# Loading the edge targets as contiguous group rows, transposing them on TensorE, and re-laying the start-up scratch and base computation around them

A Trainium2 kernel in raw Bass, reviewed for correctness before it was run.

## The reference

~~~python
import numpy as np
import jax
import jax.numpy as jnp
def _softmax(x, axis=-1):
    return jax.nn.softmax(x, axis=axis)
def _gelu(x):
    return jax.nn.gelu(x, approximate=True)
def _silu(x):
    return jax.nn.silu(x)
def _sigmoid(x):
    return jax.nn.sigmoid(x)
def _layernorm(x, axis=-1, eps=1e-05):
    m = jnp.mean(x, axis=axis, keepdims=True)
    v = jnp.var(x, axis=axis, keepdims=True)
    return (x - m) / jnp.sqrt(v + eps)
def _scatter_add(tgt, idx, src, axis=0):
    return tgt.at[idx].add(src)
def _segment_sum(src, seg, n):
    return jax.ops.segment_sum(src, seg, n)
kernel_name = 'mk_gnn_preln_d1_gnn_r8_5a7bb6'
def setup_inputs(seed: int=0):
    np.random.seed(seed)
    _w = jnp.asarray
    def _rec_inputs():
        import jax
        import jax.numpy as jnp
        _gk = jax.random.key(seed)
        x = 0.0001712 + 1 * jax.random.normal(jax.random.fold_in(_gk, 1), (12500, 16), jnp.float32)
        src = jax.random.randint(jax.random.fold_in(_gk, 2), (400000,), 0, 12500, jnp.int32)
        dst = jax.random.randint(jax.random.fold_in(_gk, 3), (400000,), 0, 12500, jnp.int32)
        _o = jnp.argsort(dst, stable=True)
        src = src[_o]
        dst = dst[_o]
        edge_attr_8 = 0.000714719 + 1.00021 * jax.random.normal(jax.random.fold_in(_gk, 11), (400000, 8), jnp.float32)
        return (x, src, dst, edge_attr_8)
    x, src, dst, edge_attr_8 = _rec_inputs()
    def _L0_gnn_setup():
        import jax, jax.numpy as jnp
        import numpy as np
        N_NODES = 6250
        N_EDGES = 50000
        D = 16
        E_FEAT = 8
        N_LAYERS = 3
        BN_EPS = 1e-05
        def _nnconv(x, src, dst, edge_attr, ew, eb, rw, rb):
            W = (edge_attr @ ew + eb).reshape(edge_attr.shape[0], x.shape[1], rw.shape[1])
            xj = x[src]
            msg = jnp.einsum('ei,eio->eo', xj, W)
            agg = jax.ops.segment_sum(msg, dst, num_segments=x.shape[0])
            return agg + x @ rw + rb
        def _batchnorm(x, gamma, beta):
            mean = jnp.mean(x, axis=0)
            var = jnp.mean(jnp.square(x - mean), axis=0)
            return (x - mean) * jax.lax.rsqrt(var + BN_EPS) * gamma + beta
        key = jax.random.key(seed)
        ks = jax.random.split(key, 12)
        x = jax.random.normal(ks[0], (N_NODES, D), dtype=jnp.float32)
        edge_index = jax.random.randint(ks[1], (2, N_EDGES), 0, N_NODES, dtype=jnp.int64)
        edge_attr = jax.random.normal(ks[2], (N_EDGES, E_FEAT), dtype=jnp.float32)
        s = 0.1
        edge_w = jax.random.normal(ks[3], (N_LAYERS, E_FEAT, D * D), dtype=jnp.float32) * s
        edge_b = jax.random.normal(ks[4], (N_LAYERS, D * D), dtype=jnp.float32) * s
        root_w = jax.random.normal(ks[5], (N_LAYERS, D, D), dtype=jnp.float32) * s
        root_b = jax.random.normal(ks[6], (N_LAYERS, D), dtype=jnp.float32) * s
        bn_gamma = jnp.ones((N_LAYERS - 1, D), dtype=jnp.float32)
        bn_beta = jnp.zeros((N_LAYERS - 1, D), dtype=jnp.float32)
        pred_w = jax.random.normal(ks[7], (D, D), dtype=jnp.float32) * s
        pred_b = jax.random.normal(ks[8], (D,), dtype=jnp.float32) * s
        return {'x': x, 'edge_index': edge_index, 'edge_attr': edge_attr, 'edge_w': edge_w, 'edge_b': edge_b, 'root_w': root_w, 'root_b': root_b, 'bn_gamma': bn_gamma, 'bn_beta': bn_beta, 'pred_w': pred_w, 'pred_b': pred_b}
    _L0_gnn_all = _L0_gnn_setup()
    _L0_gnn_in = {k: v for k, v in _L0_gnn_all.items() if k in ('edge_w', 'edge_b', 'root_w', 'root_b', 'bn_gamma', 'bn_beta', 'pred_w', 'pred_b')}
    del _L0_gnn_all
    return {'x': x, 'src': src, 'dst': dst, 'edge_attr_8': edge_attr_8, 'L0_gnn_edge_w': _L0_gnn_in['edge_w'], 'L0_gnn_edge_b': _L0_gnn_in['edge_b'], 'L0_gnn_root_w': _L0_gnn_in['root_w'], 'L0_gnn_root_b': _L0_gnn_in['root_b'], 'L0_gnn_bn_gamma': _L0_gnn_in['bn_gamma'], 'L0_gnn_bn_beta': _L0_gnn_in['bn_beta'], 'L0_gnn_pred_w': _L0_gnn_in['pred_w'], 'L0_gnn_pred_b': _L0_gnn_in['pred_b']}
def reference(x, src, dst, edge_attr_8, L0_gnn_edge_w, L0_gnn_edge_b, L0_gnn_root_w, L0_gnn_root_b, L0_gnn_bn_gamma, L0_gnn_bn_beta, L0_gnn_pred_w, L0_gnn_pred_b):
    import jax
    import jax.numpy as jnp
    def _L0_gnn_ref(x, edge_index, edge_attr, edge_w, edge_b, root_w, root_b, bn_gamma, bn_beta, pred_w, pred_b):
        import jax, jax.numpy as jnp
        import numpy as np
        N_NODES = 6250
        N_EDGES = 50000
        D = 16
        E_FEAT = 8
        N_LAYERS = 3
        BN_EPS = 1e-05
        def _nnconv(x, src, dst, edge_attr, ew, eb, rw, rb):
            W = (edge_attr @ ew + eb).reshape(edge_attr.shape[0], x.shape[1], rw.shape[1])
            xj = x[src]
            msg = jnp.einsum('ei,eio->eo', xj, W)
            agg = jax.ops.segment_sum(msg, dst, num_segments=x.shape[0])
            return agg + x @ rw + rb
        def _batchnorm(x, gamma, beta):
            mean = jnp.mean(x, axis=0)
            var = jnp.mean(jnp.square(x - mean), axis=0)
            return (x - mean) * jax.lax.rsqrt(var + BN_EPS) * gamma + beta
        src, dst = (edge_index[0], edge_index[1])
        h = x
        for i in range(N_LAYERS - 1):
            h = _nnconv(h, src, dst, edge_attr, edge_w[i], edge_b[i], root_w[i], root_b[i])
            h = _batchnorm(h, bn_gamma[i], bn_beta[i])
            h = jax.nn.relu(h)
        h = _nnconv(h, src, dst, edge_attr, edge_w[-1], edge_b[-1], root_w[-1], root_b[-1])
        h = jax.nn.relu(h)
        return h @ pred_w + pred_b
    edge_index = jnp.stack([src, dst])
    h = jnp.maximum(_layernorm(x, axis=-1), 0.0)
    x = x + _L0_gnn_ref(h, edge_index, edge_attr_8, L0_gnn_edge_w, L0_gnn_edge_b, L0_gnn_root_w, L0_gnn_root_b, L0_gnn_bn_gamma, L0_gnn_bn_beta, L0_gnn_pred_w, L0_gnn_pred_b)
    return x
_drawn_inputs = setup_inputs
def setup_inputs(seed=0):
    import zlib
    import numpy as np
    out = dict(_drawn_inputs(seed))
    spreads = {'L0_gnn_bn_gamma': (1.0, 0.2), 'L0_gnn_bn_beta': (0.0, 0.1)}
    factors = {'L0_gnn_root_b': 7.314}
    for name, (base, spread) in spreads.items():
        noise = np.random.default_rng([zlib.crc32(name.encode()), seed]).standard_normal(out[name].shape)
        drawn = base * np.exp(spread * noise) if base else spread * noise
        out[name] = jnp.asarray(drawn.astype(out[name].dtype))
    for name, factor in factors.items():
        out[name] = (out[name] * factor).astype(out[name].dtype)
    return out
~~~

## The kernel before

This version passed the check below.

Parts that the change does not touch are left out, as marked.

~~~python
from contextlib import ExitStack
import concourse.bass as bass
from concourse import mybir
P = 128
ALU = mybir.AluOpType
ACT = mybir.ActivationFunctionType
AX_X = mybir.AxisListType.X
F32 = mybir.dt.float32
F32R = mybir.dt.float32r
I16 = mybir.dt.int16
I32 = mybir.dt.int32
U8 = mybir.dt.uint8
TILES = 25
RUN = 5
BLOCKS = TILES // RUN
PICKS = (10, 10, 11, 10)
MOST = max(PICKS)
FOLD = 4
FINE = 28
ROWS = 448
PASSES = 2 * FOLD - 1
BANKS = 4
SLOTS = 5
PAIR = 2
GANG = 4
SPAN = 100
SHIFTS = 4
QUAD = 4
MERGE_AT = 3
SEND_AT = 8
HALF = MOST - 5
KEYS = 3
TURNS = 3
BREATH = 7
TRIPLE = 3
WIN = 32
FAR_WIN = 112
NODE_P = 125
ROOM = 4
SUB = 4
EPS = 1e-5
PARTS_OF_ROWS = (0, 15, 21, 25)
ROOT_AT = 17
NORM_AT = 20
SPREAD_P = 120
CREDIT = SLOTS
def gnn_kernel(nc, x, src, dst, edge_attr, edge_w, edge_b, root_w, root_b, gamma, beta, pred_w, pred_b, out):
    N, D = x.shape
    E, F = edge_attr.shape
    L = edge_w.shape[0]
    FD = F * D
    GE = P * TILES
    G = E // GE
    BODIES = G // SLOTS
    PER = N // NODE_P
    CHUNKS = PER // SUB
    CN = NODE_P * SUB
    NB = G * BLOCKS
    R = -(-NB // GANG)
    QROUNDS = QUAD * BLOCKS // GANG
    FAR = -(-N // FAR_WIN)
# ... lines 62 to 64 left out
    SELW = FINE * D
    HALF_P = P // 2
    PLACES = FINE * ROWS
    assert SELW <= 512 and PLACES >= N and 2 * ROWS == PASSES * P
    table = nc.dram_tensor("node_table", [PLACES, D], F32, kind="Internal").ap()
    keys = nc.dram_tensor("edge_keys", [G, MOST * P], I16, kind="Internal").ap()
    def picks(g):
        return PICKS[g % len(PICKS)]
    def fetches(g):
        return TILES - picks(g)
    def first_pick(g):
        return MOST - picks(g)
    def parts(g):
        return slice(first_pick(g), HALF), slice(HALF, MOST)
    def total(of, k):
        return k // G * sum(map(of, range(G))) + sum(map(of, range(k % G)))
    def picks_before(k):
        return total(picks, k)
    def blocks_of(a, tail=""):
        return a.rearrange(f"(n p j) {tail} -> n p j {tail}", p=P, j=RUN)
    src_b, dst_b, ea_b = blocks_of(src), blocks_of(dst), blocks_of(edge_attr, "f")
    with ExitStack() as ctx:
        def sb(name, shape, dt=F32):
            return ctx.enter_context(nc.sbuf_tensor(name, shape, dt))
        def ps(name, shape):
            return ctx.enter_context(nc.psum_tensor(name, shape, F32))
        def sem(name):
            return ctx.enter_context(nc.semaphore(name))
        idx = [sb(f"idx{u}", [P, TILES - min(PICKS)], I32) for u in range(SLOTS)]
        ea = [sb(f"ea{u}", [P, TILES, F]) for u in range(SLOTS)]
        WIDTH = D + FD
        rows_room = sb("rows_room", [P, PER * D])
        rows = rows_room[0:NODE_P, :].rearrange("p (m d) -> p m d", d=D)
        xbig = sb("xbig", [P, TRIPLE * TILES * WIDTH])
        xw = [xbig[:, i * TILES * WIDTH:(i + 1) * TILES * WIDTH].rearrange("p (a b) -> p a b", b=WIDTH)
              for i in range(TRIPLE)]
# ... lines 101 to 117 left out
        NODES = FOLD * SELW
        nodes_raw, nodes_cut = (xbig[:, i * NODES:(i + 1) * NODES].rearrange("p (k f d) -> p k f d", k=FOLD, d=D)
                                for i in range(2))
        dst_rel = sb("dst_rel", [P, NB, RUN], I16)
        base_i = sb("base_i", [P, R], I32)
        base_f = sb("base_f", [P, R * GANG])
        slide = sb("slide", [P, R])
        merge = [sb(f"merge{i}", [P, SPAN]) for i in range(SHIFTS)]
        far_i = sb("far_i", [P, 1], I32)
        KEYED = MOST * P
        USED = max(PER * D, NODES)
        assert G <= P and KEYED <= HALF * SELW and PER * D <= HALF * SELW
        key16 = key_all[0:G, KEYS - 1, :, :]
        fine_f = spread[0:G, :, :, :].rearrange("p a b c -> p (a b c)")[:, 0:KEYED].rearrange("g (t p) -> g t p", p=P)
        low_at = max(USED + NB * RUN, 2 * NODES)
        src_at = low_at + 3 * R * GANG
        SOURCES = (BLOCKS - BLOCKS // 2) * RUN * P
        assert N + WIN < 1 << 15 and src_at + SOURCES + KEYED <= TRIPLE * TILES * WIDTH
        src_rows = xbig[0:G, src_at:src_at + SOURCES].bitcast(I32)
        by_tile = src_rows.rearrange("g (a p j) -> g a j p", a=SOURCES // (RUN * P), j=RUN)
        place = xbig[0:G, src_at + SOURCES:src_at + SOURCES + KEYED].rearrange("g (t p) -> g t p", p=P)
        dst_at = xbig[:, USED:USED + NB * RUN].rearrange("p (n j) -> p n j", j=RUN)
        low_p = xbig[:, low_at:low_at + NB]
        below_f = xbig[:, low_at:low_at + R * GANG]
        low_d = xbig[0:G, low_at + R * GANG:low_at + R * GANG + NB]
        apart_f = xbig[:, low_at + 2 * R * GANG:low_at + 3 * R * GANG]
        agg = sb("agg", [D, N + FAR_WIN])
        x_nm = xbig[0:NODE_P, 0:PER * D].rearrange("p (m d) -> p m d", d=D)
        stage = [h_room[0:NODE_P, u * SUB * D:(u + 1) * SUB * D].rearrange("p (a b) -> p a b", b=D)
                 for u in range(SLOTS)]
        hT = [sb(f"hT{u}", [D, SUB, NODE_P]) for u in range(SLOTS - ROOM)]
        hT += [h_room[0:D, i * CN:(i + 1) * CN].rearrange("d (a b) -> d a b", b=NODE_P) for i in range(ROOM)]
# ... lines 150 to 163 left out
        LAST_OF_FIRST = L * G - 1 - (L * G - 1) % TRIPLE
        assert CHUNKS * NODE_P <= TILES * WIDTH and LAST_OF_FIRST < L * G - 1
        ENDS = [0, 7, 13, 19, CHUNKS]
# ... lines 167 to 200 left out
        far_col = sb("far_col", [P, 1])
        far_col_i = sb("far_col_i", [P, 1], I32)
        bank = [ps(f"bank{i}", [P, 512]) for i in range(8)]
        QUADS = -(-G // QUAD)
        p_z = [bank[i][:, 0:D + FD] for i in range(PAIR)]
        p_zT = [bank[2][:, i * 2 * SPAN:i * 2 * SPAN + SPAN] for i in range(PAIR)]
        p_zxT = [bank[2][0:D, i * 2 * SPAN + SPAN:(i + 1) * 2 * SPAN] for i in range(PAIR)]
        assert PAIR * 2 * SPAN <= 512
        p_agg = [bank[2][q % GANG * WIN:q % GANG * WIN + D, q // GANG * SPAN:(q // GANG + 1) * SPAN]
                 for q in range(QROUNDS)]
        p_far, p_far_agg = bank[0][0:FAR_WIN, 0:D + FD], bank[1][0:D, 0:FAR_WIN]
        p_farT, p_farxT = bank[2][:, 0:FAR_WIN], bank[2][0:D, FAR_WIN:2 * FAR_WIN]
        p_sel = [bank[3 + i][:, 0:SELW] for i in range(BANKS)]
        p_t = [bank[i][0:NODE_P, 0:SUB * D].rearrange("p (m d) -> p m d", d=D) for i in range(TURNS)]
        WIDE = TILES * F
        assert PAIR * WIDE + FAR_WIN <= 512
        p_ea = [bank[7][:, i * WIDE:(i + 1) * WIDE].rearrange("p (j f) -> p j f", f=F) for i in range(PAIR)]
        p_col = bank[7][:, PAIR * WIDE:PAIR * WIDE + FAR_WIN]
        p_pred = [bank[i][0:NODE_P, :].rearrange("p (m d) -> p m d", d=D) for i in range(len(ENDS) - 1)]
        p_norm = bank[6][0:NODE_P, 0:2 * D]
        p_r = [bank[i][0:D, 0:CN].rearrange("d (m p) -> d m p", m=SUB) for i in range(TURNS, 2 * TURNS)]
        p_root = [bank[TURNS + i // GANG][i % GANG * WIN:i % GANG * WIN + D, 0:CN].rearrange("d (m p) -> d m p", m=SUB)
                  for i in range(2 * GANG)]
        s_const = sem("const_loaded")
        s_dst = sem("dst_loaded")
        s_iota = sem("iota_done")
        s_v = sem("vector_step")
        s_base = sem("base_step")
        s_baseT = sem("base_step_of_tensor")
        s_flag = sem("flag_ready")
        s_ident = sem("ident_ready")
        s_var = sem("variance_ready")
        s_std = sem("std_ready")
        s_rows = sem("rows_ready")
        s_table = sem("table_written")
        s_w = sem("weights_set")
        s_stats = sem("chunk_stats")
        s_bn = sem("norm_ready")
# ... lines 239 to 344 left out
        def _(sp):
            for some in slice(0, SPREAD_P), slice(SPREAD_P, NODE_P):
                sp.dma_start(x_nm[some, :, :], x.rearrange("(p m) d -> p m d", m=PER)[some, :, :]).then_inc(s_x, 16)
            sp.dma_start(w_all[:], edge_w.rearrange("l f (i o) -> (f i) l o", o=D)).then_inc(s_const, 16)
            sp.dma_start(eb_all[:], edge_b.rearrange("l (i o) -> i l o", o=D)).then_inc(s_const, 16)
# ... lines 350 to 353 left out
            sp.dma_start(pw[:], pred_w).then_inc(s_const, 16)
            sp.dma_start(pb[:], pred_b[None, :].to_broadcast([NODE_P, D])).then_inc(s_const, 16)
            def write_table(layer):
                by_node = table[0:N, :].rearrange("(p m) d -> p m d", m=PER)
                if layer == 0:
                    sp.wait_ge(s_rows, 1)
                    for some in slice(0, SPREAD_P), slice(SPREAD_P, NODE_P):
                        sp.dma_start(by_node[some, :, :], rows[some, :, :]).then_inc(s_table, 16)
                else:
                    for k in range(len(PARTS_OF_ROWS) - 1):
                        sp.wait_ge(s_rows, 1 + (layer - 1) * (len(PARTS_OF_ROWS) - 1) + k + 1)
                        here = slice(PARTS_OF_ROWS[k] * SUB, PARTS_OF_ROWS[k + 1] * SUB)
                        sp.dma_start(by_node[:, here, :], rows[:, here, :]).then_inc(s_table, 16)
# ... lines 367 to 375 left out
            def load_far(layer):
                with sp.Fori(0, NB) as n:
                    sp.wait_ge(s_fgo, layer * NB + n + 1)
                    sp.dma_start(far_idx, src_b[bass.ds(n, 1), :, :].rearrange("n p j -> (n p) j")).then_inc(s_fload, 16)
                    sp.dma_start(far_ea, ea_b[bass.ds(n, 1), :, :, :].rearrange("n p j f -> (n p) j f")
                                 ).then_inc(s_fload, 16)
            def load_edges(layer, b, u):
# ... lines 383 to 385 left out
                sp.dma_start(idx[u][:].rearrange("p (a j) -> p a j", j=RUN),
                             src_b[n:n + blocks, :, :].rearrange("a p j -> p a j")).then_inc(s_idx[u], 16)
                sp.dma_start(ea[u][:].rearrange("p (a j) f -> p a (j f)", j=RUN),
                             ea_b[n:n + BLOCKS, :, :, :].rearrange("a p j f -> p a (j f)")).then_inc(s_idx[u], 16)
            def load_keys(layer, b, u):
                sp.wait_ge(s_keyd, 16)
                sp.wait_ge(s_low, (layer * G + b * SLOTS) * 2 + (2 * u + 2 * CREDIT - 2))
                g = b * SLOTS + u
                sp.dma_start(key[u % KEYS][:, first_pick(g):MOST, :].rearrange("p t e -> p (t e)"),
                             keys[g:g + 1, first_pick(g) * P:MOST * P].to_broadcast([P, picks(g) * P])).then_inc(s_key[u], 16)
            AHEAD = 2
            def load_others(layer):
# ... lines 398 to 403 left out
                if layer == L - 1:
                    sp.wait_ge(s_node, (layer * 2 + 1) * CHUNKS + CREDIT)
                    sp.dma_start(last_x, x.rearrange("(p m) d -> p m d", m=PER)).then_inc(s_last_x, 16)
                far = farthest(sp)
                with sp.If(far > WIN - 1):
                    load_far(layer)
                sp.sem_inc(s_mark, 1)
            for u in range(SLOTS):
                load_edges(0, 0, u)
            sp.wait_ge(s_pad, 1)
            sp.dma_start(table[N:PLACES, :], pad[:]).then_inc(s_padw, 16)
            sp.dma_start(dst_at.bitcast(I32)[:, 0:NB // 2, :],
                         dst_b[0:NB // 2, :, :].rearrange("n p j -> p n j")).then_inc(s_dst, 16)
            write_table(0)
            for u in range(AHEAD):
                load_keys(0, 0, u)
            for layer in range(L - 1):
                load_others(layer)
                for u in range(SLOTS):
                    load_edges(layer + 1, 0, u)
                for u in range(AHEAD):
                    load_keys(layer + 1, 0, u)
                write_table(layer + 1)
            load_others(L - 1)
            for k in range(len(ENDS) - 1):
                sp.wait_ge(s_res, k + 1)
                here = slice(ENDS[k] * SUB, ENDS[k + 1] * SUB)
                sp.dma_start(out.rearrange("(p m) d -> p m d", m=PER)[:, here, :], rows[:, here, :]).then_inc(s_out, 16)
            sp.wait_ge(s_out, (len(ENDS) - 1) * 16)
        @block.gpsimd
        def _(pool):
# ... lines 435 to 438 left out
            def gather_far(layer):
                with pool.Fori(0, NB) as n:
                    pool.wait_ge(s_fload, (layer * NB + n) * 32 + 32)
                    apart(pool)
                    for j in range(RUN):
# ... lines 444 to 474 left out
        def _(dve):
            steps = [0]
            def step(ins):
                steps[0] += 1
                ins.then_inc(s_v, 1)
# ... lines 480 to 499 left out
            nc.vector.tensor_copy(p_col, col[:, 0:FAR_WIN]).then_inc(s_col, 1)
            nc.vector.tensor_scalar(ident[:], col[:], row[:, 0:1], None, ALU.is_equal).then_inc(s_ident, 1)
            dve.wait_ge(s_x, 2 * 16)
            step(nc.vector.tensor_reduce(ln_m[:], x_nm, AX_X, ALU.add))
            step(nc.vector.tensor_scalar(ln_m[:], ln_m[:], 1.0 / D, None, ALU.mult))
            ln_mb = ln_m[:].unsqueeze(2).to_broadcast([NODE_P, PER, D])
            step(nc.vector.tensor_tensor(rows, x_nm, ln_mb, ALU.subtract))
            squares = (spread[0:NODE_P, :, :, :].rearrange("p a b c -> p (a b c)")[:, 0:PER * D]
                       .rearrange("p (m d) -> p m d", d=D))
            step(nc.vector.tensor_tensor(squares, rows, rows, ALU.mult))
            nc.vector.tensor_reduce(ln_v[:], squares, AX_X, ALU.add).then_inc(s_var, 1)
            dve.wait_ge(s_std, 1)
            step(nc.vector.reciprocal(ln_r[:], ln_v[:]))
            ln_rb = ln_r[:].unsqueeze(2).to_broadcast([NODE_P, PER, D])
            step(nc.vector.tensor_tensor(rows, rows, ln_rb, ALU.mult))
            nc.vector.tensor_scalar(rows, rows, 0.0, None, ALU.max).then_inc(s_rows, 1)
            dve.wait_ge(s_src, 16)
            spans = [(slice(MOST - 2 * RUN, MOST), by_tile[:, SOURCES // (RUN * P) - 2:, :, :].rearrange("g a j p -> g a j p"), RUN)]
            if MOST > 2 * RUN:
                spans.append((slice(0, MOST - 2 * RUN), by_tile[:, 0:1, 2 * RUN - MOST:, :], MOST - 2 * RUN))
            def cells(of, tiles, j):
                return of[:, tiles, :].rearrange("g (a j) p -> g a j p", j=j)
            for tiles, numbers, j in spans:
                last = nc.vector.tensor_scalar(cells(place.bitcast(I32), tiles, j), numbers, 1.0 / FINE, 0.5 / FINE - 0.5,
                                               ALU.mult, ALU.add)
            step(last)
            step(nc.vector.tensor_scalar(fine_f, place.bitcast(I32), float(FINE), None, ALU.mult))
            for tiles, numbers, j in spans:
                last = nc.vector.tensor_tensor(cells(fine_f, tiles, j), numbers, cells(fine_f, tiles, j), ALU.subtract)
            step(last)
            step(nc.vector.tensor_scalar(fine_f, fine_f, float(FINE), None, ALU.is_ge))
            nc.vector.tensor_tensor(key16, fine_f, place.bitcast(I32), ALU.add).then_inc(s_key16, 1)
            dve.wait_ge(s_key16, 1)
            step(nc.vector.tensor_scalar(place, key16, float(FINE), None, ALU.mult))
            for tiles, numbers, j in spans:
                last = nc.vector.tensor_tensor(cells(fine_f, tiles, j), numbers, cells(place, tiles, j), ALU.subtract)
            last.then_inc(s_finef, 1)
            for c in range(-(-MOST // GANG)):
                some = min(GANG, MOST - c * GANG)
                dve.wait_ge(s_fineT, c + 1)
                nc.vector.tensor_copy(fine[:, :, c * GANG:c * GANG + some].rearrange("p g t -> p t g"),
                                      bank[c][:, 0:some * G].rearrange("p (t g) -> p t g", g=G)).then_inc(s_fine, 1)
            dve.wait_ge(s_dst, 32)
            step(nc.vector.tensor_copy(dst_at, dst_at.bitcast(I32)))
            step(nc.vector.tensor_reduce(low_p, dst_at, AX_X, ALU.min))
            step(nc.vector.memset(ones[:], 1.0))
            dve.sem_inc(s_base, 1)
            dve.wait_ge(s_baseT, 1)
            nc.vector.tensor_reduce(low_c[:, 0:GANG], bank[0][0:G, 0:GANG * P].rearrange("g (c p) -> g c p", p=P), AX_X,
                                    ALU.min)
            step(nc.vector.tensor_reduce(low_c[:, GANG:BLOCKS], bank[2][0:G, 0:P], AX_X, ALU.min))
            for c in range(BLOCKS):
                last = nc.vector.tensor_scalar(low_d[:, c * G:(c + 1) * G], ident[0:G, 0:G], low_c[:, c:c + 1], None,
                                               ALU.mult)
            last.then_inc(s_base, 1)
            dve.wait_ge(s_baseT, 2)
            nc.vector.tensor_copy(base_f[:, 0:GANG * G], bank[1][:, 0:GANG * G])
            step(nc.vector.tensor_copy(base_f[:, GANG * G:NB], bank[2][:, P:P + G]))
            base_4 = base_f[:].rearrange("p (r c) -> p r c", c=GANG)
            apart_4 = apart_f.rearrange("p (r c) -> p r c", c=GANG)
            nc.vector.tensor_copy(base_i[:], base_4[:, :, 0])
            step(nc.vector.tensor_tensor(apart_4, base_4, base_4[:, :, 0:1].to_broadcast([P, R, GANG]), ALU.subtract))
            for c in range(GANG):
                q = slice(c * WIN, (c + 1) * WIN)
                last = nc.vector.tensor_scalar(slide[q, :], apart_4[q, :, c], row[q, 0:1], float(-c * WIN), ALU.add, ALU.add)
            step(last)
            step(nc.vector.tensor_scalar(below_f, apart_f, 0.0, float(WIN), ALU.is_lt, ALU.mult))
            step(nc.vector.tensor_tensor(base_f[:], base_f[:], below_f, ALU.subtract))
            step(nc.vector.tensor_scalar(apart_f, apart_f, float(SPAN - WIN), float(WIN), ALU.is_gt, ALU.mult))
            step(nc.vector.tensor_tensor(base_f[:], base_f[:], apart_f, ALU.subtract))
            step(nc.vector.tensor_tensor(dst_rel[:], dst_at, base_f[:, 0:NB].unsqueeze(2).to_broadcast([P, NB, RUN]),
                                         ALU.subtract))
            nc.vector.tensor_reduce(far_p[:], dst_rel[:].rearrange("p n j -> p (n j)"), AX_X,
                                    ALU.max).then_inc(s_base, 1)
            dve.wait_ge(s_baseT, 3)
            step(nc.vector.tensor_reduce(far_a[0:1, :], bank[0][0:1, 0:P], AX_X, ALU.max))
            nc.vector.tensor_copy(far_i[0:1, :], far_a[0:1, :]).then_inc(s_flag, 1)
            def set_weights(layer):
                nc.vector.tensor_copy(w_now[:], w_all[:, bass.ds(layer, 1), :].rearrange("p l o -> p (l o)"))
                nc.vector.tensor_copy(eb_now[:], eb_all[:, bass.ds(layer, 1), :].rearrange("p l o -> p (l o)"))
                nc.vector.tensor_copy(rw_now[:], rw_all[:, bass.ds(layer, 1), :].rearrange("p l o -> p (l o)")
                                      ).then_inc(s_w, 1)
            def root_sums(layer):
                for c, u, n in node_chunks(dve, layer * 2 * CHUNKS):
                    dve.wait_ge(s_root, n + (1 + CREDIT))
                    nc.vector.tensor_scalar(run_of(c), p_root[c % len(p_root)], rb_all[:, bass.ds(layer, 1)], None,
                                            ALU.add).then_inc(s_node, 1)
                dve.wait_ge(s_node, (layer * 2 + 1) * CHUNKS + CREDIT)
                apart(dve)
            def segments_far(layer):
                with dve.Fori(0, NB) as n:
# ... lines 591 to 593 left out
                    nc.vector.tensor_scalar(far_rel, dst_rel[:, bass.ds(n, 1), :].rearrange("p n j -> p (n j)"),
                                            float(FAR_WIN - WIN), None, ALU.add).then_inc(s_fv, 1)
                    nc.vector.tensor_scalar(far_col[:], base_f[:, bass.ds(n, 1)], float(WIN - FAR_WIN), None,
                                            ALU.add).then_inc(s_fv, 1)
                    dve.wait_ge(s_fload, m0 * 32 + 32)
                    dve.wait_ge(s_fgath, m0 * (16 * RUN) + 16 * RUN)
                    products(x_far, x_far[:, :, 0:D], far_ea).then_inc(s_fprod, 1)
                    with dve.Fori(0, FAR) as w:
                        m = m0 * FAR + w
                        dve.wait_ge(s_fv, done + w * 3 + 2)
                        nc.vector.tensor_scalar(far_rel, far_rel, -float(FAR_WIN), None, ALU.add).then_inc(s_fv, 1)
                        nc.vector.tensor_scalar(far_col[:], far_col[:], float(FAR_WIN), float(N), ALU.add,
                                                ALU.min).then_inc(s_fv, 1)
                        dve.wait_ge(s_fv, done + w * 3 + 4)
                        onehots(far_hot, far_rel).then_inc(s_fhot, 1)
# ... lines 609 to 642 left out
            def compare_targets(layer, b, u):
                k = layer * G + b * SLOTS + u
                if k >= TRIPLE:
                    dve.wait_ge(s_round, summed(k - TRIPLE))
                n = (b * SLOTS + u) * BLOCKS
                onehots(hot[(b * SLOTS + u) % TRIPLE][:], dst_rel[:, n:n + BLOCKS, :].rearrange("p n j -> p (n j)")).then_inc(s_hot, 1)
            def set_masks(layer, b, u):
                k = layer * G + b * SLOTS + u
# ... lines 651 to 659 left out
            def take_picks(layer, b, u, half):
# ... lines 661 to 666 left out
                for t in range(t0, t1):
                    n = before + t - first_pick(k % G)
                    dve.wait_ge(s_pick, n + 1)
                    nc.vector.tensor_tensor(
                        spread[:, t - t0, :, :],
                        mask[k % PAIR][:, t, :].unsqueeze(1).to_broadcast([P, D, FINE]),
                        p_sel[n % BANKS].rearrange("p (d f) -> p d f", d=D), ALU.mult).then_inc(s_taken, 1)
                dve.wait_ge(s_taken, n + 1)
                nc.vector.tensor_reduce(xg[u % SLOTS][:, TILES - MOST + t0:TILES - MOST + t1, :],
                                        spread[:, 0:t1 - t0, :, :], AX_X, ALU.add).then_inc(s_xg, 1)
            def multiply_picked(layer, b, u):
                k = layer * G + b * SLOTS + u
                dve.wait_ge(s_ea, k + 1)
                dve.wait_ge(s_xg, k * 2 + 2)
                if k >= TRIPLE:
                    dve.wait_ge(s_round, summed(k - TRIPLE))
                taken = slice(fetches(k % G), TILES)
                products(xw[k % TRIPLE][:, taken, :], xg[u][:, taken, :], p_ea[k % PAIR][:, taken, :])
# ... lines 685 to 761 left out
            BN_STEPS = 4 + 2 * (len(PARTS_OF_ROWS) - 1)
            for layer in range(L - 1):
# ... lines 764 to 770 left out
                for c, u, n in node_chunks(dve, (layer * 2 + 1) * CHUNKS):
                    nc.vector.bn_stats(bn_s[:, bass.ds(c, 1), :].rearrange("d c s -> d (c s)"),
                                       agg[:, bass.ds(c * CN, CN)]).then_inc(s_stats, 1)
                dve.wait_ge(s_stats, layer * CHUNKS + CHUNKS)
                apart(dve)
                nc.vector.bn_aggr(bn_m[:], bn_s.rearrange("d c s -> d (c s)")).then_inc(s_var, 1)
# ... lines 777 to 783 left out
                nc.vector.tensor_scalar(bn_diag[:, D:2 * D], ident[0:D, 0:D], bn_b[:], None,
                                        ALU.mult).then_inc(s_diag, 1)
                set_weights(layer + 1)
                dve.wait_ge(s_norm, layer + 1)
                scale, shift = (p_norm[:, i * D:(i + 1) * D].unsqueeze(1) for i in range(2))
                for k in range(len(PARTS_OF_ROWS) - 1):
                    dve.wait_ge(s_node, (layer * 2 + 1) * CHUNKS + PARTS_OF_ROWS[k + 1] + CREDIT)
                    here = rows[:, PARTS_OF_ROWS[k] * SUB:PARTS_OF_ROWS[k + 1] * SUB, :]
                    link(nc.vector.tensor_tensor(here, here, scale.to_broadcast(here.shape), ALU.mult))
                    link(nc.vector.tensor_tensor(here, here, shift.to_broadcast(here.shape), ALU.add))
                    nc.vector.tensor_scalar(here, here, 0.0, None, ALU.max).then_inc(s_rows, 1)
                assert taken[0] == BN_STEPS
                compare_targets(layer + 1, 0, 0)
# ... lines 797 to 806 left out
            dve.wait_ge(s_clear, 1)
            for k in range(len(ENDS) - 1):
                for i in strips(k, False):
                    to, of = strip(k, i)
                    nc.vector.tensor_scalar(to, of, 0.0, None, ALU.max).then_inc(s_relu_dve, 1)
                if k:
                    finish(k - 1)
            finish(len(ENDS) - 2)
        @block.scalar
        def _(act):
            act.dma_start(src_rows, src.rearrange("(g e) -> g e", g=G)[:, GE - SOURCES:GE]).then_inc(s_src, 16)
            act.wait_ge(s_var, 1)
            nc.scalar.activation(ln_v[:], ln_v[:], ACT.Sqrt, bias=eps[0:NODE_P, :], scale=1.0 / D).then_inc(s_std, 1)
            act.dma_start(dst_at.bitcast(I32)[:, NB // 2:NB, :],
                          dst_b[NB // 2:NB, :, :].rearrange("n p j -> p n j")).then_inc(s_dst, 16)
            act.wait_ge(s_rows, 1)
            for cb in range(CHUNKS // SLOTS):
                if cb == 1:
                    act.wait_ge(s_key16, 1)
                    act.dma_start(keys, key16.rearrange("g t p -> g (t p)")).then_inc(s_keyd, 16)
                for u in range(SLOTS):
                    c = cb * SLOTS + u
                    nc.scalar.activation(stage[u], rows[:, bass.ds(c * SUB, SUB), :], ACT.Copy).then_inc(s_stage, 1)
                for u in range(SLOTS):
                    c = cb * SLOTS + u
                    act.wait_ge(s_chT, cb * SLOTS + (u + 1))
                    nc.scalar.activation(chunk_of(c), p_r[u % TURNS], ACT.Copy).then_inc(s_first, 1)
            act.wait_ge(s_first, CHUNKS)
            def normed(number, **norm):
                for c, u, n in node_chunks(act, number * CHUNKS):
# ... lines 837 to 855 left out
            def copy_segments_far(layer):
                with act.Fori(0, NB) as n:
                    with act.Fori(0, FAR) as w:
# ... lines 859 to 863 left out
                        nc.scalar.activation(far_zxT, p_farxT, ACT.Copy).then_inc(s_fzT, 1)
            def compare_keys(layer, b, u, half, between=None):
                body = layer * BODIES + b + u // SLOTS
                k = layer * G + b * SLOTS + u
# ... lines 868 to 885 left out
            def copy_picked_rows(layer, b, u):
                k = layer * G + b * SLOTS + u
                act.wait_ge(s_xg, k * 2 + 2)
                if k >= TRIPLE:
                    act.wait_ge(s_round, summed(k - TRIPLE))
                taken = slice(fetches(k % G), TILES)
                nc.scalar.activation(xw[k % TRIPLE][:, taken, 0:D], xg[u][:, taken, :], ACT.Copy).then_inc(s_xc, 1)
            def copy_fetched_rows(layer, b, u):
                k = layer * G + b * SLOTS + u
                landed(act, layer, b * SLOTS + u)
                here = slice(0, fetches(k % G))
                nc.scalar.activation(xw[k % TRIPLE][:, here, 0:D], xg[u][:, here, :], ACT.Copy).then_inc(s_xc, 1)
            def copy_segments(layer):
                for u, half in ((0, 0), (0, 1), (1, 0), (1, 1)):
# ... lines 900 to 929 left out
            act.wait_ge(s_clear, 1)
            for k in range(len(ENDS) - 1):
                for i in strips(k, True):
                    to, of = strip(k, i)
                    nc.scalar.activation(to, of, ACT.Relu).then_inc(s_relu_act, 1)
        @block.tensor
        def _(pe):
            for _ in range(CREDIT):
                pe.sem_inc(s_root, 1)
            pe.wait_ge(s_ident, 1)
            pe.wait_ge(s_finef, 1)
            for c in range(-(-MOST // GANG)):
                for t in range(c * GANG, min(c * GANG + GANG, MOST)):
                    last = nc.tensor.transpose(bank[c][:, t % GANG * G:(t % GANG + 1) * G], fine_f[:, t, :], ident[0:G, 0:G])
                last.then_inc(s_fineT, 1)
            def find_bases():
                pe.wait_ge(s_fine, -(-MOST // GANG))
                pe.wait_ge(s_base, 1)
                for c in range(BLOCKS):
                    to = bank[0][0:G, c * P:(c + 1) * P] if c < GANG else bank[2][0:G, 0:P]
                    last = nc.tensor.transpose(to, low_p[:, c * G:(c + 1) * G], ident[:])
                last.then_inc(s_baseT, 1)
                pe.wait_ge(s_base, 2)
                nc.tensor.matmul(bank[1][:, 0:GANG * G], ones[0:G, :], low_d[:, 0:GANG * G], start=True, stop=True)
                nc.tensor.matmul(bank[2][:, P:P + G], ones[0:G, :], low_d[:, GANG * G:NB], start=True,
                                 stop=True).then_inc(s_baseT, 1)
                pe.wait_ge(s_base, 3)
                nc.tensor.transpose(bank[0][0:1, 0:P], far_p[:], ident[:]).then_inc(s_baseT, 1)
            for cb in range(CHUNKS // SLOTS):
                if cb == CHUNKS // SLOTS - 2:
                    find_bases()
                for u in range(SLOTS):
                    pe.wait_ge(s_stage, cb * SLOTS + (u + 1))
                    if u >= TURNS:
                        pe.wait_ge(s_first, cb * SLOTS + (u - TURNS + 1))
                    for m in range(SUB):
                        last = nc.tensor.transpose(p_r[u % TURNS][:, m, :], stage[u][:, m, :],
                                                   ident[0:NODE_P, 0:NODE_P])
                    last.then_inc(s_chT, 1)
            pe.wait_ge(s_first, CHUNKS)
            def root_products(layer):
                pe.wait_ge(s_w, layer + 1)
                apart(pe)
                for c, u, n in node_chunks(pe, layer * 2 * CHUNKS):
                    pe.wait_ge(s_hT, layer * CHUNKS + c + 1)
                    pe.wait_ge(s_node, max(n - len(p_root) + 1, n - c) + CREDIT)
                    nc.tensor.matmul(p_root[c % len(p_root)], rw_now[:], hT[u][:], start=True, stop=True).then_inc(s_root, 1)
            root_products(0)
            def sum_round(layer, r):
# ... lines 979 to 988 left out
            def segment_sums_far(layer):
                with pe.Fori(0, NB) as n:
                    pe.wait_ge(s_fprod, layer * NB + n + 1)
                    apart(pe)
                    with pe.Fori(0, FAR) as w:
# ... lines 994 to 1000 left out
                        nc.tensor.transpose(p_farT, far_z[:, D:D + FD], ident[0:FAR_WIN, 0:FAR_WIN])
                        nc.tensor.transpose(p_farxT, far_z[:, 0:D], ident[0:FAR_WIN, 0:FAR_WIN]).then_inc(s_fT, 1)
                        pe.wait_ge(s_fzT, m + 1)
                        nc.tensor.matmul(p_far_agg, w_now[:], far_zT, start=True, stop=False)
                        nc.tensor.matmul(p_far_agg, eb_now[:], far_zxT, start=False, stop=True).then_inc(s_fmm, 1)
            def pick(layer, b, u, t):
                k = layer * G + b * SLOTS + u
# ... lines 1008 to 1018 left out
            def transpose_round(layer, r):
                n = layer * R + r
                pe.wait_ge(s_merge, n + 1)
                nc.tensor.matmul(p_zT[n % PAIR], z[r % PAIR][:, D:D + FD], merge[r % SHIFTS][:], start=True, stop=True)
                nc.tensor.matmul(p_zxT[n % PAIR], z[r % PAIR][:, 0:D], merge[r % SHIFTS][:], start=True, stop=True).then_inc(s_T, 1)
            def transpose_rounds(layer, rounds):
                if rounds:
# ... lines 1026 to 1043 left out
            def segment_sums(layer):
                pe.wait_ge(s_nodes, layer + 1)
                apart(pe)
                pe.wait_ge(s_node, (layer * 2 + 1) * CHUNKS + CREDIT)
                apart(pe)
                for t in range(first_pick(0), MOST):
# ... lines 1050 to 1073 left out
            for layer in range(L - 1):
                segment_sums(layer)
                pe.wait_ge(s_sum, layer + 1)
                for c, u, n in node_chunks(pe, (layer * 2 + 1) * CHUNKS):
# ... lines 1078 to 1082 left out
                    if c == NORM_AT:
                        pe.wait_ge(s_diag, layer + 1)
                        nc.tensor.matmul(p_norm, ones[0:D, 0:NODE_P], bn_diag[:], start=True, stop=True).then_inc(s_norm, 1)
                root_products(layer + 1)
            segment_sums(L - 1)
# ... lines 1088 to 1094 left out
def kernel(**inputs):
# ... lines 1096 to 1108 left out
    for name, a in laid.items():
        a = _np.ascontiguousarray(a)
        arrays[f"in_{name}"] = a
        args.append(nc.dram_tensor(f"in_{name}", a.shape, _mybir.dt.from_np(a.dtype), kind="ExternalInput").ap())
    o = nc.dram_tensor("out_x", w["x"].shape, _mybir.dt.float32, kind="ExternalOutput").ap()
# ... lines 1114 to 1117 left out
~~~

## The change

The start-up phase used to fetch `dst` straight into its per-partition layout with short strided runs. It now loads one contiguous 3200-edge row per group, casts it to float, and turns it into `dst_at` with 25 TensorE transposes and seven VectorE copies. Block minima come directly from the rows, so the five `low_p` transposes and one TensorE/VectorE round trip are gone. The scratch views in `xbig` are packed again, and the base matmuls move behind the node-chunk transposes.

~~~diff
--- before.py
+++ after.py
@@ -81,9 +81,9 @@
     def picks_before(k):
         return total(picks, k)
     def blocks_of(a, tail=""):
         return a.rearrange(f"(n p j) {tail} -> n p j {tail}", p=P, j=RUN)
-    src_b, dst_b, ea_b = blocks_of(src), blocks_of(dst), blocks_of(edge_attr, "f")
+    src_b, ea_b = blocks_of(src), blocks_of(edge_attr, "f")
     with ExitStack() as ctx:
         def sb(name, shape, dt=F32):
             return ctx.enter_context(nc.sbuf_tensor(name, shape, dt))
         def ps(name, shape):
@@ -128,17 +128,21 @@
         USED = max(PER * D, NODES)
         assert G <= P and KEYED <= HALF * SELW and PER * D <= HALF * SELW
         key16 = key_all[0:G, KEYS - 1, :, :]
         fine_f = spread[0:G, :, :, :].rearrange("p a b c -> p (a b c)")[:, 0:KEYED].rearrange("g (t p) -> g t p", p=P)
-        low_at = max(USED + NB * RUN, 2 * NODES)
-        src_at = low_at + 3 * R * GANG
+        src_at = USED
         SOURCES = (BLOCKS - BLOCKS // 2) * RUN * P
-        assert N + WIN < 1 << 15 and src_at + SOURCES + KEYED <= TRIPLE * TILES * WIDTH
+        low_at = max(USED + NB * RUN, 2 * NODES, src_at + SOURCES + KEYED)
+        assert N + WIN < 1 << 15
         src_rows = xbig[0:G, src_at:src_at + SOURCES].bitcast(I32)
         by_tile = src_rows.rearrange("g (a p j) -> g a j p", a=SOURCES // (RUN * P), j=RUN)
         place = xbig[0:G, src_at + SOURCES:src_at + SOURCES + KEYED].rearrange("g (t p) -> g t p", p=P)
         dst_at = xbig[:, USED:USED + NB * RUN].rearrange("p (n j) -> p n j", j=RUN)
-        low_p = xbig[:, low_at:low_at + NB]
+        EACH = RUN * BLOCKS
+        rows_at = low_at + 3 * R * GANG
+        dst_rows = xbig[0:G, rows_at:rows_at + EACH * P]
+        dst_by = dst_rows.rearrange("g (a p j) -> g a j p", p=P, j=RUN)
+        assert rows_at + EACH * P <= TRIPLE * TILES * WIDTH and GANG * G <= 512
         below_f = xbig[:, low_at:low_at + R * GANG]
         low_d = xbig[0:G, low_at + R * GANG:low_at + R * GANG + NB]
         apart_f = xbig[:, low_at + 2 * R * GANG:low_at + 3 * R * GANG]
         agg = sb("agg", [D, N + FAR_WIN])
@@ -207,8 +211,10 @@
         p_zxT = [bank[2][0:D, i * 2 * SPAN + SPAN:(i + 1) * 2 * SPAN] for i in range(PAIR)]
         assert PAIR * 2 * SPAN <= 512
         p_agg = [bank[2][q % GANG * WIN:q % GANG * WIN + D, q // GANG * SPAN:(q // GANG + 1) * SPAN]
                  for q in range(QROUNDS)]
+        p_dst = [bank[i][:, 0:GANG * G].rearrange("p (e g) -> p e g", g=G) for i in (6, 0, 1, 2)]
+        DGROUPS = -(-EACH // GANG)
         p_far, p_far_agg = bank[0][0:FAR_WIN, 0:D + FD], bank[1][0:D, 0:FAR_WIN]
         p_farT, p_farxT = bank[2][:, 0:FAR_WIN], bank[2][0:D, FAR_WIN:2 * FAR_WIN]
         p_sel = [bank[3 + i][:, 0:SELW] for i in range(BANKS)]
         p_t = [bank[i][0:NODE_P, 0:SUB * D].rearrange("p (m d) -> p m d", d=D) for i in range(TURNS)]
@@ -225,8 +231,11 @@
         s_dst = sem("dst_loaded")
         s_iota = sem("iota_done")
         s_v = sem("vector_step")
         s_base = sem("base_step")
+        s_dcast = sem("dst_in_float")
+        s_dT = sem("dst_transposed")
+        s_dcopy = sem("dst_copied")
         s_baseT = sem("base_step_of_tensor")
         s_flag = sem("flag_ready")
         s_ident = sem("ident_ready")
         s_var = sem("variance_ready")
@@ -411,10 +420,8 @@
             for u in range(SLOTS):
                 load_edges(0, 0, u)
             sp.wait_ge(s_pad, 1)
             sp.dma_start(table[N:PLACES, :], pad[:]).then_inc(s_padw, 16)
-            sp.dma_start(dst_at.bitcast(I32)[:, 0:NB // 2, :],
-                         dst_b[0:NB // 2, :, :].rearrange("n p j -> p n j")).then_inc(s_dst, 16)
             write_table(0)
             for u in range(AHEAD):
                 load_keys(0, 0, u)
             for layer in range(L - 1):
@@ -512,8 +519,10 @@
             step(nc.vector.reciprocal(ln_r[:], ln_v[:]))
             ln_rb = ln_r[:].unsqueeze(2).to_broadcast([NODE_P, PER, D])
             step(nc.vector.tensor_tensor(rows, rows, ln_rb, ALU.mult))
             nc.vector.tensor_scalar(rows, rows, 0.0, None, ALU.max).then_inc(s_rows, 1)
+            dve.wait_ge(s_dst, 2 * 16)
+            nc.vector.tensor_copy(dst_rows, dst_rows.bitcast(I32)).then_inc(s_dcast, 1)
             dve.wait_ge(s_src, 16)
             spans = [(slice(MOST - 2 * RUN, MOST), by_tile[:, SOURCES // (RUN * P) - 2:, :, :].rearrange("g a j p -> g a j p"), RUN)]
             if MOST > 2 * RUN:
                 spans.append((slice(0, MOST - 2 * RUN), by_tile[:, 0:1, 2 * RUN - MOST:, :], MOST - 2 * RUN))
@@ -533,27 +542,28 @@
             step(nc.vector.tensor_scalar(place, key16, float(FINE), None, ALU.mult))
             for tiles, numbers, j in spans:
                 last = nc.vector.tensor_tensor(cells(fine_f, tiles, j), numbers, cells(place, tiles, j), ALU.subtract)
             last.then_inc(s_finef, 1)
+            nc.vector.memset(ones[:], 1.0)
+            by_edge = dst_at.rearrange("p n j -> p (n j)").rearrange("p (g e) -> p e g", e=EACH)
+            for c in range(DGROUPS):
+                some = min(GANG, EACH - c * GANG)
+                dve.wait_ge(s_dT, c + 1)
+                nc.vector.tensor_copy(by_edge[:, c * GANG:c * GANG + some, :], p_dst[c % len(p_dst)][:, 0:some, :]
+                                      ).then_inc(s_dcopy, 1)
+            dve.wait_ge(s_dcast, 1)
+            step(nc.vector.tensor_reduce(low_c[:], dst_rows.rearrange("g (a e) -> g a e", a=BLOCKS), AX_X, ALU.min))
+            low_by = low_d.rearrange("g (i c) -> g c i", c=BLOCKS)
+            for c in range(BLOCKS):
+                last = nc.vector.tensor_scalar(low_by[:, c, :], ident[0:G, 0:G], low_c[:, c:c + 1], None, ALU.mult)
+            last.then_inc(s_base, 1)
             for c in range(-(-MOST // GANG)):
                 some = min(GANG, MOST - c * GANG)
                 dve.wait_ge(s_fineT, c + 1)
                 nc.vector.tensor_copy(fine[:, :, c * GANG:c * GANG + some].rearrange("p g t -> p t g"),
                                       bank[c][:, 0:some * G].rearrange("p (t g) -> p t g", g=G)).then_inc(s_fine, 1)
-            dve.wait_ge(s_dst, 32)
-            step(nc.vector.tensor_copy(dst_at, dst_at.bitcast(I32)))
-            step(nc.vector.tensor_reduce(low_p, dst_at, AX_X, ALU.min))
-            step(nc.vector.memset(ones[:], 1.0))
-            dve.sem_inc(s_base, 1)
             dve.wait_ge(s_baseT, 1)
-            nc.vector.tensor_reduce(low_c[:, 0:GANG], bank[0][0:G, 0:GANG * P].rearrange("g (c p) -> g c p", p=P), AX_X,
-                                    ALU.min)
-            step(nc.vector.tensor_reduce(low_c[:, GANG:BLOCKS], bank[2][0:G, 0:P], AX_X, ALU.min))
-            for c in range(BLOCKS):
-                last = nc.vector.tensor_scalar(low_d[:, c * G:(c + 1) * G], ident[0:G, 0:G], low_c[:, c:c + 1], None,
-                                               ALU.mult)
-            last.then_inc(s_base, 1)
-            dve.wait_ge(s_baseT, 2)
+            dve.wait_ge(s_dcopy, DGROUPS)
             nc.vector.tensor_copy(base_f[:, 0:GANG * G], bank[1][:, 0:GANG * G])
             step(nc.vector.tensor_copy(base_f[:, GANG * G:NB], bank[2][:, P:P + G]))
             base_4 = base_f[:].rearrange("p (r c) -> p r c", c=GANG)
             apart_4 = apart_f.rearrange("p (r c) -> p r c", c=GANG)
@@ -570,9 +580,9 @@
             step(nc.vector.tensor_tensor(dst_rel[:], dst_at, base_f[:, 0:NB].unsqueeze(2).to_broadcast([P, NB, RUN]),
                                          ALU.subtract))
             nc.vector.tensor_reduce(far_p[:], dst_rel[:].rearrange("p n j -> p (n j)"), AX_X,
                                     ALU.max).then_inc(s_base, 1)
-            dve.wait_ge(s_baseT, 3)
+            dve.wait_ge(s_baseT, 2)
             step(nc.vector.tensor_reduce(far_a[0:1, :], bank[0][0:1, 0:P], AX_X, ALU.max))
             nc.vector.tensor_copy(far_i[0:1, :], far_a[0:1, :]).then_inc(s_flag, 1)
             def set_weights(layer):
                 nc.vector.tensor_copy(w_now[:], w_all[:, bass.ds(layer, 1), :].rearrange("p l o -> p (l o)"))
@@ -814,12 +824,14 @@
             finish(len(ENDS) - 2)
         @block.scalar
         def _(act):
             act.dma_start(src_rows, src.rearrange("(g e) -> g e", g=G)[:, GE - SOURCES:GE]).then_inc(s_src, 16)
+            act.wait_ge(s_x, 2 * 16)
+            for some in slice(0, SPREAD_P), slice(SPREAD_P, G):
+                act.dma_start(dst_rows.bitcast(I32)[some, :], dst.rearrange("(g e) -> g e", g=G)[some, :]
+                              ).then_inc(s_dst, 16)
             act.wait_ge(s_var, 1)
             nc.scalar.activation(ln_v[:], ln_v[:], ACT.Sqrt, bias=eps[0:NODE_P, :], scale=1.0 / D).then_inc(s_std, 1)
-            act.dma_start(dst_at.bitcast(I32)[:, NB // 2:NB, :],
-                          dst_b[NB // 2:NB, :, :].rearrange("n p j -> p n j")).then_inc(s_dst, 16)
             act.wait_ge(s_rows, 1)
             for cb in range(CHUNKS // SLOTS):
                 if cb == 1:
                     act.wait_ge(s_key16, 1)
@@ -936,37 +948,47 @@
         def _(pe):
             for _ in range(CREDIT):
                 pe.sem_inc(s_root, 1)
             pe.wait_ge(s_ident, 1)
-            pe.wait_ge(s_finef, 1)
-            for c in range(-(-MOST // GANG)):
-                for t in range(c * GANG, min(c * GANG + GANG, MOST)):
-                    last = nc.tensor.transpose(bank[c][:, t % GANG * G:(t % GANG + 1) * G], fine_f[:, t, :], ident[0:G, 0:G])
-                last.then_inc(s_fineT, 1)
+            def turn_targets(groups):
+                pe.wait_ge(s_dcast, 1)
+                for c in groups:
+                    if c >= len(p_dst):
+                        pe.wait_ge(s_dcopy, c - len(p_dst) + 1)
+                    for e in range(c * GANG, min(c * GANG + GANG, EACH)):
+                        last = nc.tensor.transpose(p_dst[c % len(p_dst)][:, e % GANG, :], dst_by[:, e // RUN, e % RUN, :],
+                                                   ident[0:G, 0:G])
+                    last.then_inc(s_dT, 1)
+            def turn_fine():
+                pe.wait_ge(s_finef, 1)
+                pe.wait_ge(s_dcopy, DGROUPS)
+                for c in range(-(-MOST // GANG)):
+                    for t in range(c * GANG, min(c * GANG + GANG, MOST)):
+                        last = nc.tensor.transpose(bank[c][:, t % GANG * G:(t % GANG + 1) * G], fine_f[:, t, :],
+                                                   ident[0:G, 0:G])
+                    last.then_inc(s_fineT, 1)
             def find_bases():
                 pe.wait_ge(s_fine, -(-MOST // GANG))
                 pe.wait_ge(s_base, 1)
-                for c in range(BLOCKS):
-                    to = bank[0][0:G, c * P:(c + 1) * P] if c < GANG else bank[2][0:G, 0:P]
-                    last = nc.tensor.transpose(to, low_p[:, c * G:(c + 1) * G], ident[:])
-                last.then_inc(s_baseT, 1)
-                pe.wait_ge(s_base, 2)
                 nc.tensor.matmul(bank[1][:, 0:GANG * G], ones[0:G, :], low_d[:, 0:GANG * G], start=True, stop=True)
                 nc.tensor.matmul(bank[2][:, P:P + G], ones[0:G, :], low_d[:, GANG * G:NB], start=True,
                                  stop=True).then_inc(s_baseT, 1)
-                pe.wait_ge(s_base, 3)
+                pe.wait_ge(s_base, 2)
                 nc.tensor.transpose(bank[0][0:1, 0:P], far_p[:], ident[:]).then_inc(s_baseT, 1)
+            turn_targets(range(len(p_dst)))
             for cb in range(CHUNKS // SLOTS):
-                if cb == CHUNKS // SLOTS - 2:
-                    find_bases()
+                if cb == 2:
+                    turn_targets(range(len(p_dst), DGROUPS))
+                    turn_fine()
                 for u in range(SLOTS):
                     pe.wait_ge(s_stage, cb * SLOTS + (u + 1))
                     if u >= TURNS:
                         pe.wait_ge(s_first, cb * SLOTS + (u - TURNS + 1))
                     for m in range(SUB):
                         last = nc.tensor.transpose(p_r[u % TURNS][:, m, :], stage[u][:, m, :],
                                                    ident[0:NODE_P, 0:NODE_P])
                     last.then_inc(s_chT, 1)
+            find_bases()
             pe.wait_ge(s_first, CHUNKS)
             def root_products(layer):
                 pe.wait_ge(s_w, layer + 1)
                 apart(pe)
~~~

## The check

The check is the build for the chip, then a run in the instruction-level simulator with its race detector on. The run must end, and the outputs must be finite and agree with the reference within bounds. The ways it can end:

A. it passes
B. a data race: two accesses to the same memory (SBUF, PSUM or DRAM) that nothing orders, a PSUM bank conflict among them
C. a semaphore race: a wait that different increments can meet, or an increment or clear that is not ordered with a wait and can change what the wait sees
D. deadlock or hang: instructions wait on each other for ever, whether the build finds the cycle, the simulator stops, or the run times out
E. NaN or inf turns up in an output or on the way
F. wrong values: finite, but they differ from the reference by more than the check allows
G. a read of memory that was never written or still holds another tile's data, or an access out of bounds
H. the build refuses the kernel: no space, an operand or instruction that the hardware rules do not allow, or a check of the builder such as low-precision accumulation
I. the chip stops the program with an error

## The review, before the run

**Scratch layout in `xbig` (10800 columns).**
- `USED` is 1792. `src_rows` is 1792–3712, `place` 3712–5120 and `dst_at` 1792–4917.
- `low_at` is max(4917, 3584, 5120) = 5120, so `below_f` is 5120–5748, `low_d` 5748–6373 and `apart_f` 6376–7004.
- `dst_rows` is 7004–10204, inside the room. `x_nm` ends at 1600. Only `dst_at` lies over live scratch, namely `src_rows` and `place`.

**`dst_at` over `src_rows` and `place`.** The last readers are the two VectorE subtractions that end in `last.then_inc(s_finef, 1)`. The first overwriting access is the VectorE copy into `by_edge`, after `memset(ones)`. No semaphore orders the two: `s_dT` for groups 0–3 depends only on `s_dcast`, which is earlier, and groups 4–6 do not wait on `s_finef` either. VectorE program order alone protects this. It is a write after a read in one in-order queue. The Trainium skill's VectorE page warns about same-engine read-after-write, which is not this case. The source DMA is covered by `s_src`, and the last write to `place` is stepped.

**PSUM.** `p_dst` uses banks 6, 0, 1, 2; chunk transposes use 3–5.
- Groups 4, 5, 6 reuse banks 6, 0, 1 after `s_dcopy` ≥ 1, 2, 3, which are exactly the copies that freed them.
- `turn_fine` waits for `s_dcopy` = 7 before banks 0–2.
- `find_bases` waits for all three `s_fine` before banks 1, 2 and 0.
- No bank has two engines in it unordered.

**Semaphore counts.**
- `s_dst`: two DMAs, 32, waited at 32.
- `s_x`: 32 in total, waited at 32.
- `s_dT` and `s_dcopy`: 7 each, since ceil(25/4) = 7.
- `s_base` now totals 2 and `s_baseT` 2; the visible waits were renumbered. A left-out wait for the old totals would hang.

**Cycles.** VectorE blocks on `s_dT` ≥ 5 until TensorE reaches `cb == 2`. That needs ten staged chunks from ScalarE. ScalarE needs `s_rows` and, at `cb == 1`, `s_key16`, both given before VectorE enters that loop. `s_dcast` needs the DMAs that ScalarE issues before its `s_var` wait. `find_bases` needs only VectorE work already reachable. No cycle.

**Indices.** Edge `g*3200 + a*640 + p*5 + j` goes through `dst_by[:, a, j, :]` to `by_edge` column `g*25 + a*5 + j`. That equals `n*5 + j` with `n = g*5 + a`, the old layout. `low_c[g, a]` is a minimum over 640 contiguous targets. `low_by` writes column `g*5 + c`, so all 625 columns of `low_d` are filled. The last group has one tile, matched by `some = 1`.

**Same-engine RAW.** `low_c` is stepped. `dst_rows` is guarded by `s_dcast`, and `dst_at` by `dve.wait_ge(s_dcopy, DGROUPS)`. `ones` loses its step, but the later `s_base` increment on VectorE covers it for TensorE.

**Numerics.** Targets below 12500 are exact in fp32. The cast, transpose and ones-matmul are of kinds that the old code already used on such values.

**Reuse of `xbig` as `xw`.** TensorE's reads of `dst_rows` finish before chunk 10, and VectorE waits for them. One ordering did move. `find_bases` used to stand before chunks 15–24, so ScalarE's `s_chT` waits implied that VectorE had finished with `dst_at` and `apart_f`. They no longer imply it. `root_products(0)` still follows `find_bases` and waits for `s_w`. `set_weights` is defined after the base work, so `s_w` should come after it. ScalarE's reuse of the five `hT` slots should therefore carry the order through `s_root`. The code for that, and for whoever writes `nodes_cut`, is not shown.

**Least trust:** the implicit orderings around `xbig`, meaning the unfenced same-engine overwrite by `by_edge` and the first writes of `nodes_cut` and `xw` after the move of `find_bases`.

A 0.73, B 0.13, C 0.01, D 0.04, E 0.01, F 0.03, G 0.02, H 0.03, I 0.00

Forecast: A

## The result

The version failed with a data race.

~~~text
RaceCondition: Single-core race (core 0)
WRITE(xbig) without proper synchronization with prior op READ(xbig) which is DVE instruction #30, but this WRITE is only synchronized with DVE instructions through #29.
Prior Instruction I-20772 : DVE TensorTensor wait:S[vector_step]>=12 out=[dt.float32@spread_set+128:[[2688, 125], [1, 1280]]] in=[dt.int32@xbig_set+2432:[[10800, 125], [640, 2], [1, 5], [5, 128]], dt.float32@xbig_set+3840:[[10800, 125], [1, 1280]]] op=AluOpType.subtract 
Current Instruction I-20776 : DVE TensorCopy wait:S[dst_transposed]>=1 out=[dt.float32@xbig_set+1792:[[10800, 128], [1, 4], [25, 125]]] in=[dt.float32@bank6_set:[[512, 128], [1, 500]]]  update:S[dst_copied]++1
~~~

## The repair

A later version passed the same check. Against the failing version:

~~~diff
--- before.py
+++ after.py
@@ -538,18 +538,19 @@
             step(last)
             step(nc.vector.tensor_scalar(fine_f, fine_f, float(FINE), None, ALU.is_ge))
             nc.vector.tensor_tensor(key16, fine_f, place.bitcast(I32), ALU.add).then_inc(s_key16, 1)
             dve.wait_ge(s_key16, 1)
             step(nc.vector.tensor_scalar(place, key16, float(FINE), None, ALU.mult))
             for tiles, numbers, j in spans:
                 last = nc.vector.tensor_tensor(cells(fine_f, tiles, j), numbers, cells(place, tiles, j), ALU.subtract)
             last.then_inc(s_finef, 1)
             nc.vector.memset(ones[:], 1.0)
+            dve.wait_ge(s_finef, 1)
             by_edge = dst_at.rearrange("p n j -> p (n j)").rearrange("p (g e) -> p e g", e=EACH)
             for c in range(DGROUPS):
                 some = min(GANG, EACH - c * GANG)
                 dve.wait_ge(s_dT, c + 1)
                 nc.vector.tensor_copy(by_edge[:, c * GANG:c * GANG + some, :], p_dst[c % len(p_dst)][:, 0:some, :]
                                       ).then_inc(s_dcopy, 1)
             dve.wait_ge(s_dcast, 1)
             step(nc.vector.tensor_reduce(low_c[:], dst_rows.rearrange("g (a e) -> g a e", a=BLOCKS), AX_X, ALU.min))
             low_by = low_d.rearrange("g (i c) -> g c i", c=BLOCKS)
~~~

## Why

The change moves `src_rows` and `place` under `dst_at`. With D = 16, `USED` is 1792. `dst_at` is `xbig` columns 1792 to 4916. The new `src_at = USED` puts `src_rows` at 1792–3711 and `place` at 3712–5119. Before the change, `src_at` was 4917 + 1884 = 6801, so the three views were disjoint and no order was needed between them.

The overlapping accesses are both on VectorE. The reads are in the second subtraction loop, `cells(fine_f, tiles, j), numbers, cells(place, tiles, j), ALU.subtract`, which ends in `last.then_inc(s_finef, 1)`. The write is the later copy into `by_edge`.

The tool's addresses identify the exact pair. The prior op reads `xbig` from 2432, which is the ten-tile span of `numbers`, and from 3840, which is 3712 + 128 and so tile 1 onward of `place`. Its float32 second input in `xbig` marks it as this loop, since the earlier subtraction takes `fine_f` there. It is the first span; the one-tile span follows and carries the `s_finef` increment.

The current op writes columns 1792 + 25g + e for e = 0..3 and g = 0..124. These run from 1792 to 4895 and overlap both read ranges, 2432–3711 and 3840–5119. It waits for `dst_transposed` >= 1, so it is the copy of trip c = 0.

Nothing VectorE has waited for proves that the read is finished:
- The read instruction itself waits for `vector_step` >= 12. This fits the message's "only synchronized with DVE instructions through #29", where #29 would be the stepped write of `place`.
- Neither subtraction span is stepped, and VectorE does not wait for `s_finef` before the copies.
- `s_dT` for groups 0–3 comes from `turn_targets`, which waits only for `s_dcast`, an earlier VectorE increment. TensorE's wait for `s_finef` is in `turn_fine`, which is called after all seven groups. So `s_dT` for groups 0–3 carries no news of the subtractions.

The detector does not take program order on VectorE as ordering, and it reports the write as unsynchronized.

The repair is one line, `dve.wait_ge(s_finef, 1)`, placed before the copies. `s_finef` is raised by the last subtraction, after which both spans have been read. The waiter stands after the holder in the same stream, so the wait cannot block for ever. The wait is a real completion order between the reads and every one of the seven copies. It also covers the one-tile span, whose `place` columns 3712–3839 the first copy overwrites too. `memset(ones[:], 1.0)` stays before the wait and has nothing to do with the fault.

No other line changed, and that version passed. The bank reuse through `s_dcopy`, the renumbered `s_base` and `s_baseT`, the `dst_rows` loads and the move of `find_bases` are therefore clean under this check.

Laying all of these views side by side in `xbig` would not fit: 1792 + 3125 + 1884 + 1920 + 1408 + 3200 = 13329 columns against 10800. The exact instruction numbered #29 is inferred, because the body of `step` and its first uses are partly left out.

## On a chip

Nothing shown says that it would do harm: both accesses are in VectorE's one in-order queue, with the second span and a memset between the reported read and the write. The Trainium skill's VectorE page measures stale data for a same-engine read after a write, and there one intervening op removed it; it gives no measurement for a write by one instruction after a read by an earlier one. No chip run is shown, so this is the checker's objection with harm unproven.

## The review in hindsight

The review found the exact pair and then dismissed it. It wrote "No semaphore orders the two" and traced correctly that `s_dT` for groups 0–3 depends only on `s_dcast`. The step that went wrong is "VectorE program order alone protects this. It is a write after a read in one in-order queue." That assumes the race detector accepts queue order for a write after a read, because the skill page's warning is about a read after a write. The page's silence on the other direction was taken as permission.

The question was what the check refuses: two accesses that nothing it counts as order separates. The code pointed the same way. In the printed part of this start-up section, dependent VectorE operations are fenced by `step(...)` or by an explicit wait such as `dve.wait_ge(s_key16, 1)`, although all of them sit in the same queue. A new overlap with no such wait stood out against that pattern, and `s_finef` was already there to be waited for.

The "Least trust" paragraph named "the unfenced same-engine overwrite by `by_edge`", yet B got 0.13. The conclusions of the rest of the tracing, on banks, counts, cycles and indices, fit the one-line repair passing.

## What to carry to other kernels

When scratch views are packed again, list each pair that now shares columns and find, for each, a semaphore wait or an explicit drain proving that the old view's last accesses, on each engine and DMA that uses it, have finished. Program order on one engine did not satisfy the race detector here, for a write after a read. Where reader and writer share an engine, a wait on another engine's semaphore does not help if nothing before its increment waited, directly or through other semaphores, for the reader in question.
